# Expert feed-forward stage: weights read in place from the resident expert table instead of through per-block copies on the Vector engine

A Trainium2 kernel in raw Bass, reviewed for correctness before it was run.

## The reference

~~~python
import numpy as np
import jax
import jax.numpy as jnp
def _softmax(x, axis=-1):
    return jax.nn.softmax(x, axis=axis)
def _gelu(x):
    return jax.nn.gelu(x, approximate=True)
def _silu(x):
    return jax.nn.silu(x)
def _sigmoid(x):
    return jax.nn.sigmoid(x)
def _layernorm(x, axis=-1, eps=1e-05):
    m = jnp.mean(x, axis=axis, keepdims=True)
    v = jnp.var(x, axis=axis, keepdims=True)
    return (x - m) / jnp.sqrt(v + eps)
def _scatter_add(tgt, idx, src, axis=0):
    return tgt.at[idx].add(src)
def _segment_sum(src, seg, n):
    return jax.ops.segment_sum(src, seg, n)
kernel_name = 'mk_gnn_ffn_d1_gnn_r8_f9ee32'
def setup_inputs(seed: int=0):
    np.random.seed(seed)
    _w = jnp.asarray
    def _rec_inputs():
        import jax
        import jax.numpy as jnp
        _gk = jax.random.key(seed)
        x = -0.0003713 + 1 * jax.random.normal(jax.random.fold_in(_gk, 1), (6250, 256), jnp.float32)
        src = jax.random.randint(jax.random.fold_in(_gk, 2), (200000,), 0, 6250, jnp.int32)
        dst = jnp.minimum((6250 * jax.random.uniform(jax.random.fold_in(_gk, 3), (200000,)) ** 2.0).astype(jnp.int32), 49999)
        _o = jnp.argsort(dst, stable=True)
        src = src[_o]
        dst = dst[_o]
        edge_type_16 = jax.random.randint(jax.random.fold_in(_gk, 12), (200000,), 0, 16, jnp.int32)
        return (x, src, dst, edge_type_16)
    x, src, dst, edge_type_16 = _rec_inputs()
    def _L0_gnn_setup():
        import jax, jax.numpy as jnp
        import numpy as np
        N_NODES = 6250
        N_EDGES = 100000
        HDIM = 256
        NUMRELS = 16
        def _gru_cell(x, h, w_ih, w_hh, b_ih, b_hh):
            gi = x @ w_ih.T + b_ih
            gh = h @ w_hh.T + b_hh
            i_r, i_z, i_n = jnp.split(gi, 3, axis=-1)
            h_r, h_z, h_n = jnp.split(gh, 3, axis=-1)
            r = jax.nn.sigmoid(i_r + h_r)
            z = jax.nn.sigmoid(i_z + h_z)
            n = jnp.tanh(i_n + r * h_n)
            return (1.0 - z) * n + z * h
        key = jax.random.key(seed)
        ks = jax.random.split(key, 9)
        h = jax.random.normal(ks[0], (N_NODES, HDIM), dtype=jnp.float32)
        relvectors = jax.random.normal(ks[1], (NUMRELS, HDIM), dtype=jnp.float32)
        s = 1.0 / np.sqrt(HDIM)
        w_ih = jax.random.uniform(ks[2], (3 * HDIM, HDIM), minval=-s, maxval=s, dtype=jnp.float32)
        w_hh = jax.random.uniform(ks[3], (3 * HDIM, HDIM), minval=-s, maxval=s, dtype=jnp.float32)
        b_ih = jax.random.uniform(ks[4], (3 * HDIM,), minval=-s, maxval=s, dtype=jnp.float32)
        b_hh = jax.random.uniform(ks[5], (3 * HDIM,), minval=-s, maxval=s, dtype=jnp.float32)
        edge_src = jax.random.randint(ks[6], (N_EDGES,), 0, N_NODES, dtype=jnp.int32)
        edge_dst = jax.random.randint(ks[7], (N_EDGES,), 0, N_NODES, dtype=jnp.int32)
        edge_rel = jax.random.randint(ks[8], (N_EDGES,), 0, NUMRELS, dtype=jnp.int32)
        return {'h': h, 'relvectors': relvectors, 'w_ih': w_ih, 'w_hh': w_hh, 'b_ih': b_ih, 'b_hh': b_hh, 'edge_src': edge_src, 'edge_dst': edge_dst, 'edge_rel': edge_rel}
    _L0_gnn_all = _L0_gnn_setup()
    _L0_gnn_in = {k: v for k, v in _L0_gnn_all.items() if k in ('relvectors', 'w_ih', 'w_hh', 'b_ih', 'b_hh')}
    del _L0_gnn_all
    def _L0_ffn_setup():
        import jax, jax.numpy as jnp
        import numpy as np
        B, S, D, E, H, K = (4, 512, 256, 8, 512, 2)
        key = jax.random.key(seed)
        ks = jax.random.split(key, 6)
        x = jax.random.normal(ks[0], (B, S, D), jnp.float32)
        Wg = jax.random.normal(ks[1], (D, E), jnp.float32) * 0.02
        bg = jnp.zeros((E,), jnp.float32)
        W1 = jax.random.normal(ks[2], (E, D, H), jnp.float32) * 0.02
        b1 = jnp.zeros((E, H), jnp.float32)
        W2 = jax.random.normal(ks[3], (E, H, D), jnp.float32) * 0.02
        b2 = jnp.zeros((E, D), jnp.float32)
        return {'x': x, 'Wg': Wg, 'bg': bg, 'W1': W1, 'b1': b1, 'W2': W2, 'b2': b2}
    _L0_ffn_all = _L0_ffn_setup()
    _L0_ffn_in = {k: v for k, v in _L0_ffn_all.items() if k in ('Wg', 'bg', 'W1', 'b1', 'W2', 'b2')}
    del _L0_ffn_all
    return {'x': x, 'src': src, 'dst': dst, 'edge_type_16': edge_type_16, 'L0_gnn_relvectors': _L0_gnn_in['relvectors'], 'L0_gnn_w_ih': _L0_gnn_in['w_ih'], 'L0_gnn_w_hh': _L0_gnn_in['w_hh'], 'L0_gnn_b_ih': _L0_gnn_in['b_ih'], 'L0_gnn_b_hh': _L0_gnn_in['b_hh'], 'L0_ffn_Wg': _L0_ffn_in['Wg'], 'L0_ffn_bg': _L0_ffn_in['bg'], 'L0_ffn_W1': _L0_ffn_in['W1'], 'L0_ffn_b1': _L0_ffn_in['b1'], 'L0_ffn_W2': _L0_ffn_in['W2'], 'L0_ffn_b2': _L0_ffn_in['b2']}
def reference(x, src, dst, edge_type_16, L0_gnn_relvectors, L0_gnn_w_ih, L0_gnn_w_hh, L0_gnn_b_ih, L0_gnn_b_hh, L0_ffn_Wg, L0_ffn_bg, L0_ffn_W1, L0_ffn_b1, L0_ffn_W2, L0_ffn_b2):
    import jax
    import jax.numpy as jnp
    def _L0_gnn_ref(h, relvectors, w_ih, w_hh, b_ih, b_hh, edge_src, edge_dst, edge_rel):
        import jax, jax.numpy as jnp
        import numpy as np
        N_NODES = 6250
        N_EDGES = 100000
        HDIM = 256
        NUMRELS = 16
        def _gru_cell(x, h, w_ih, w_hh, b_ih, b_hh):
            gi = x @ w_ih.T + b_ih
            gh = h @ w_hh.T + b_hh
            i_r, i_z, i_n = jnp.split(gi, 3, axis=-1)
            h_r, h_z, h_n = jnp.split(gh, 3, axis=-1)
            r = jax.nn.sigmoid(i_r + h_r)
            z = jax.nn.sigmoid(i_z + h_z)
            n = jnp.tanh(i_n + r * h_n)
            return (1.0 - z) * n + z * h
        msg = h[edge_src] + relvectors[edge_rel]
        red = jax.ops.segment_sum(msg, edge_dst, num_segments=h.shape[0])
        return _gru_cell(red, h, w_ih, w_hh, b_ih, b_hh)
    def _L0_ffn_ref(x, Wg, bg, W1, b1, W2, b2):
        import jax, jax.numpy as jnp
        import numpy as np
        B, S, D, E, H, K = (4, 512, 256, 8, 512, 2)
        Bv, Sv, Dv = x.shape
        gate_scores = x @ Wg + bg
        _, idx = jax.lax.top_k(gate_scores, K)
        mask = jax.nn.one_hot(idx, E, dtype=x.dtype).sum(axis=-2)
        xf = x.reshape(-1, Dv)
        mf = mask.reshape(-1, E)
        h = jax.nn.gelu(jnp.einsum('td,edh->teh', xf, W1) + b1[None], approximate=False)
        y = jnp.einsum('teh,ehd->ted', h, W2) + b2[None]
        out = jnp.einsum('ted,te->td', y, mf)
        return out.reshape(Bv, Sv, Dv)
    x = x + _L0_gnn_ref(_layernorm(x, axis=-1), L0_gnn_relvectors, L0_gnn_w_ih, L0_gnn_w_hh, L0_gnn_b_ih, L0_gnn_b_hh, src, dst, edge_type_16)
    x = x + _L0_ffn_ref(_layernorm(x, axis=-1)[None], L0_ffn_Wg, L0_ffn_bg, L0_ffn_W1, L0_ffn_b1, L0_ffn_W2, L0_ffn_b2)[0]
    return x
_drawn_inputs = setup_inputs
def setup_inputs(seed=0):
    import zlib
    import numpy as np
    out = dict(_drawn_inputs(seed))
    spreads = {'L0_ffn_bg': (0.0, 0.1), 'L0_ffn_b1': (0.0, 0.374), 'L0_ffn_b2': (0.0, 0.1)}
    factors = {'L0_gnn_b_ih': 6.475, 'L0_gnn_b_hh': 7.141}
    for name, (base, spread) in spreads.items():
        noise = np.random.default_rng([zlib.crc32(name.encode()), seed]).standard_normal(out[name].shape)
        drawn = base * np.exp(spread * noise) if base else spread * noise
        out[name] = jnp.asarray(drawn.astype(out[name].dtype))
    for name, factor in factors.items():
        out[name] = (out[name] * factor).astype(out[name].dtype)
    return out
~~~

## The kernel before

This version passed the check below.

Parts that the change does not touch are left out, as marked.

~~~python
from contextlib import ExitStack
from math import ceil, floor, sqrt
import numpy as np
import concourse.bass as bass
from concourse import mybir
F32 = mybir.dt.float32
BF16 = mybir.dt.bfloat16
F16 = mybir.dt.float16
F32R = mybir.dt.float32r
I32 = mybir.dt.int32
I16 = mybir.dt.int16
U8 = mybir.dt.uint8
U32 = mybir.dt.uint32
ALU = mybir.AluOpType
ACT = mybir.ActivationFunctionType
AX = mybir.AxisListType.X
ds = bass.ds
N, D, E, R = 6250, 256, 200000, 16
NE, H = 8, 512
KT = D // 128
HS = H // 128
EPS = 1e-5
UP = 2048.0
DOWN = 1.0 / UP
BIG = 1.0e6
CH = 128
GC = 4
GE = GC * CH
GROUPS = 392
RT = -(-GROUPS // 128)
WIN = 48
STEP_G = 2
SC = STEP_G * GC
PARTS = 3
PD = 2 * D
HEAD = 212
FOUR = 76
TWO = 148
NS = (GROUPS - HEAD) // STEP_G
RING_S = 2
RING_G = RING_S * STEP_G
IDXR = 8
LEAD = 4
STEPS = GROUPS // STEP_G
HI = 49
HIS = HI + 1
AW = 8
BATCH = 128 // AW
BUFS = 8
SUB = 125
T = 2 * SUB
TILES = N // T
LN_ROWS = 48
LN_J = 8
LN_CH = LN_ROWS // LN_J
LN_REST = N - 128 * LN_ROWS
XB = 4
HALVES = 2 * NS
FREE_FROM = HALVES - 14
SPACE = 6
SLACK = 2000
BOUNDARY = int(N * (GE * HEAD / E) ** 2) // T
HEADC = T * (BOUNDARY + 1) + AW
LIVE = 4 * T
LAPS = (N - 1) // LIVE
RING0 = HEADC
ACOLS = HEADC + LIVE + WIN
BANDS = 5
BT = TILES // BANDS
BW = -(-BT * T // WIN)
assert BW * WIN <= ACOLS and HEAD % 2 == 0
TB = 256
RS = 6528
BLOCKS = (2 * N + NE * (TB - 1)) // TB
XR = 6
PADS = TB
WCH = 1024
WJOBS = 16
# ... lines 79 to 85 left out
GROUPED = edge_groups()
BATCHES = -(-len(GROUPED) // BATCH)
# ... lines 88 to 119 left out
HALF_OF, PIECE_AT, ADDED_AT, ORDER, BEGIN = plan()
ENDS = max(BEGIN[-1] + 11, HALVES + 1)
FREE_TILE = min(i for i in range(TILES) if BEGIN[i] > ADDED_AT[-1])
# ... lines 123 to 133 left out
BASES = 4 * (HEAD - TWO) + 2 * (TWO - FOUR) + FOUR + GROUPS - HEAD
TAIL_BASE = BASES - (GROUPS - HEAD)
# ... lines 136 to 145 left out
NCOL = 7 * RT + LAPS + 2
NROWC = 128
def shape_constants():
    ident = np.eye(128, dtype=np.float32)
    ramp = np.tile(np.concatenate([np.arange(WIN), np.arange(R)]).astype(np.float32), (128, 1))
    iota = np.tile(np.arange(HI * AW).astype(np.float16), (128, 1))
# ... lines 152 to 157 left out
    cols += [np.tile(np.float32(LIVE) * np.arange(1, LAPS + 1, dtype=np.float32), (128, 1))]
    cols += [(np.arange(128)[:, None] + SUB * np.arange(2)[None, :]).astype(np.float32)]
    cols = np.concatenate(cols, axis=1).astype(np.float32)
    tri = np.concatenate([np.triu(np.ones((128, 128)), 1), np.ones((128, 128))], axis=1).astype(np.float16)
    rows = np.concatenate([RS * np.arange(NE), np.tril(np.ones((NE, NE))).ravel(), np.arange(BLOCKS)]).astype(np.float32)
    assert len(rows) == NROWC
    pad = np.zeros((128, 2, D + 1), np.int32)
    pad[:, :, D] = N + np.arange(128)[:, None] + 128 * np.arange(2)[None, :]
    assert cols.shape[1] == NCOL
    cols = np.concatenate([cols, np.tile(rows, (128, 1)), pad.reshape(128, -1).view(np.float32)], axis=1)
    return ident, ramp, np.ascontiguousarray(cols), np.concatenate([iota, tri], axis=1)
def gnn_ffn_kernel(nc, x, src, dst, etype, rel, w_ih, w_hh, b_ih, b_hh, Wg, bg, W1, b1, W2, b2,
                   c_ident, c_ramp, c_cols, c_half, out):
    h_dram = nc.dram_tensor("h_table", [N, PD], F16).ap()
    w_dram = nc.dram_tensor("w_parts", [NE, 128, 4 * WCH], F16).ap()
    base_dram = nc.dram_tensor("base_table", [RT * 128 * GC], I32).ap()
    xs_dram = nc.dram_tensor("expert_rows", [NE * RS + TB, D + 1], F32).ap()
    out_dram = nc.dram_tensor("out_rows", [N + PADS, D], F32).ap()
    with ExitStack() as ctx:
        def sb(name, shape, dt=F32):
            return ctx.enter_context(nc.sbuf_tensor(name, shape, dt))
        def sem(name):
            return ctx.enter_context(nc.semaphore(name))
        ident = sb("ident", [128, 128])
        ident16 = sb("ident16", [128, 128], F16)
        ramp = sb("ramp", [128, WIN + R])
        iota = sb("iota", [128, HI * AW], F16)
        cols = sb("cols", [128, NCOL])
        lo_lim, hi_lim, w_less, is_two, is_four, lap_row, off_row = [cols[:, n * RT:(n + 1) * RT] for n in range(7)]
        laps = cols[:, 7 * RT:7 * RT + LAPS]
        tok = cols[:, 7 * RT + LAPS:7 * RT + LAPS + 2]
        tri = sb("tri", [128, 256], F16)
        rowc = sb("rowc", [128, NROWC])
        rels = sb("rels", [R, PARTS, D], BF16)
# ... lines 192 to 196 left out
        half_rz = sb("half_rz", [128, 4])
        b1c = bias[:, 0:32].rearrange("p (e s) -> p e s", e=NE)
        bihc = bias[:, 32:38]
        bhhc = bias[:, 38:44]
# ... lines 201 to 209 left out
        zero = sb("zero", [128, 1])
        src_t = sb("src_t", [128, GROUPS * GC], I16)
        dst_t = sb("dst_t", [128, GROUPS * GC], I16)
        typ_t = sb("typ_t", [128, GROUPS * GC], U8)
        base_i = sb("base_i", [1, BASES], I32)
# ... lines 215 to 217 left out
        flag = sb("flag", [1, 1], I32)
        carry = sb("carry", [128, NE])
        st = sb("st", [128, LN_J, 6])
        mv = sb("mv", [128, 2, LN_J, 2])
        var = sb("var", [128, 2, LN_J])
        std = sb("std", [128, 2, LN_J])
        rstd = sb("rstd", [128, 2, LN_J])
        nmr = sb("nmr", [128, 2, LN_J])
        idx = sb("idx", [128, IDXR, SC], I32)
        onehot = sb("onehot", [128, 2, SC, WIN], F16)
        onetype = sb("onetype", [128, 2, SC, R], F16)
        cts = sb("cts", [R, STEP_G * WIN], F16)
        ramp_w = sb("ramp_w", [128, WIN])
        with ExitStack() as third:
            def late(name, shape, dt=F32):
                return third.enter_context(nc.sbuf_tensor(name, shape, dt))
            w_all = late("w_all", [128, NE, 4 * WCH], F16)
            late("w_gap", [128, (HI * PD + 2 * HIS * 128 - NE * 4 * WCH) // 2])
            w1cur = late("w1cur", [128, 2, 2, KT, H], F16)
            w2cur = late("w2cur", [128, 2, 2, HS, D], F16)
            xrows = late("xrows", [128, XR, 2, D + 1])
            gT = late("gT", [128, 2, HS, TB])
            gh = late("gh", [128, 2, HS, TB], F16)
            gl = late("gl", [128, 2, HS, TB], F16)
            xh = late("xh", [128, 2, KT, TB], F16)
            xl = late("xl", [128, 2, KT, TB], F16)
            yo = late("yo", [128, 2, 2, D])
            b2bc = late("b2bc", [128, NE, D])
            b1cur = late("b1cur", [128, 2, HS])
            le = late("le", [1, BLOCKS, NE])
            len_ = late("len", [1, BLOCKS, NE])
            brow = late("brow", [1, 6, BLOCKS])
            tab = late("tab", [1, 2 * BLOCKS + NE], I32)
            nb = late("nb", [1, 8 * NE])
            nb_i = late("nb_i", [1, 2 * NE], I32)
        with ExitStack() as first:
            def early(name, shape, dt=F32):
                return first.enter_context(nc.sbuf_tensor(name, shape, dt))
            early("h_place", [128, HI * PD], F16)
            nat = early("nat", [128, 3, RT, GE])
            tmin = early("tmin", [128, GE])
# ... lines 259 to 270 left out
            base4 = early("base4", [128, RT, GC])
        hs = sb("hs", [128, HI, PD], F16)
        amat = sb("amat", [128, 2, HIS, 128], F16)
        ring = sb("ring", [128, RING_G, GC, PD], F16)
        h_in = sb("h_in", [SUB, 2, PD], F16)
        h_h = sb("h_h", [128, KT, T], F32R)
        h_l = sb("h_l", [128, KT, T], F32R)
# ... lines 278 to 283 left out
        xrow = sb("xrow", [SUB, 2, 2, D + 1])
        x2h = sb("x2h", [128, KT, T], F16)
        x2l = sb("x2l", [128, KT, T], F16)
        raw = sb("raw", [128, WCH])
        parts = sb("parts", [128, 2, WCH], F16)
        scores = sb("scores", [SUB, 2, NE])
        top = sb("top", [SUB, 2, 8])
        topi = sb("topi", [SUB, 2, 8], U32)
        topf = sb("topf", [SUB, 2, 8])
        m12 = sb("m12", [SUB, 2, 2, NE])
        mask = sb("mask", [SUB, 2, NE], F16)
        pos = sb("pos", [SUB, 2, NE])
        prod = sb("prod", [SUB, 2, 2, NE])
        slot_f = sb("slot_f", [SUB, 4])
        slots = sb("slots", [SUB, 2, 4], I32)
        lone = sb("lone", [128, BUFS, 128], F16)
        cone = sb("cone", [128, BUFS, HI * AW], F16)
        wone = sb("wone", [128, 2, SC, AW], F16)
        tone = sb("tone", [128, 2, SC, R], F16)
        slo_i = sb("slo_i", [128, HEAD * GC], I16)
        slo = sb("slo", [128, HEAD * GC])
        comb = sb("comb", [128, HEAD * GC])
# ... lines 306 to 309 left out
        whh_l = sb("whh_l", [128, KT, 3 * D], F32R)
        pads = c_cols[:, NCOL + NROWC:].rearrange("p (j q) -> p j q", j=2)
        nat_i = nat[:, :, :, :].bitcast(I32)
        rel_raw = oT[:, :, :].rearrange("p k t -> p (k t)")[0:R, 0:D]
        rel_rest = rT[:, :, :].rearrange("p k t -> p (k t)")[0:R, 0:D]
        P = [ctx.enter_context(nc.psum_tensor(f"P{b}", [128, 512], F32)) for b in range(8)]
        names = """
            s_const s_ones s_pads s_wnat s_weights s_rel s_ln_var s_ln_std s_ln_coef s_ln_h s_part1 s_rest1 s_natf
            s_viol s_violb s_natd s_base s_based s_tr s_dst_out s_tr_out s_flag s_bias s_zero s_small s_init
            s_head
            idx_ready onehots counts_done cts_ready agg_done acc_added
            a_ready a_used a_windows a_group a_moved a_cons a_added
            g_idx g_type g_onehot g_counts g_cts g_agg g_half g_added g_ramp
            h_loaded x_loaded x_stored h_trans hT_ready h_l_ready red_ready hn_done hn_ready r_done r_ready rhn_ready
            z_done z_ready in_done pre_n n_ready gru_ready gru_trans x1_ready var_ready std_ready x2n_ready x2_trans
            x2h_ready x2l_ready scores_done mask_ready ranks_done slots_ready
            raw_loaded w_maxed w_tops w_trans w_diag w_spread w_scales w_high w_low w_stored w_loaded
            head_free tab_ready pads_written late_loaded
            tx_done xh_ready xl_ready w1_ready w2_ready l1_done gelu_done g_high g_low l2_done y_out y_added
            out_written dve_chain late_chain
        """.split()
        (s_const, s_ones, s_pads, s_wnat, s_weights, s_rel, s_ln_var, s_ln_std, s_ln_coef, s_ln_h, s_part1, s_rest1, s_natf,
         s_viol, s_violb, s_natd, s_base, s_based, s_tr, s_dst_out, s_tr_out, s_flag, s_bias, s_zero, s_small, s_init,
         s_head,
         idx_ready, onehots, counts_done, cts_ready, agg_done, acc_added,
         a_ready, a_used, a_windows, a_group, a_moved, a_cons, a_added,
         g_idx, g_type, g_onehot, g_counts, g_cts, g_agg, g_half, g_added, g_ramp,
         h_loaded, x_loaded, x_stored, h_trans, hT_ready, h_l_ready, red_ready, hn_done, hn_ready, r_done, r_ready, rhn_ready,
         z_done, z_ready, in_done, pre_n, n_ready, gru_ready, gru_trans, x1_ready, var_ready, std_ready, x2n_ready, x2_trans,
         x2h_ready, x2l_ready, scores_done, mask_ready, ranks_done, slots_ready,
         raw_loaded, w_maxed, w_tops, w_trans, w_diag, w_spread, w_scales, w_high, w_low, w_stored, w_loaded,
         head_free, tab_ready, pads_written, late_loaded,
         tx_done, xh_ready, xl_ready, w1_ready, w2_ready, l1_done, gelu_done, g_high, g_low, l2_done, y_out, y_added,
         out_written, dve_chain, late_chain) = [sem(n) for n in names]
        s_nat = [sem(f"s_nat{n}") for n in range(3)]
        s_xc = [sem(f"s_xc{c}") for c in range(XB)]
        s_hst = [sem(f"s_hst{c}") for c in range(LN_CH + 1)]
        gathered = [sem(f"gathered{r}") for r in range(RING_G)]
        scattered = [sem(f"scattered{n}") for n in range(2)]
        x_in = [sem(f"x_in{n}") for n in range(XR)]
        def table_whole(eng):
            for c in range(LN_CH + 1):
                eng.wait_ge(s_hst[c], 16)
        def chunk_rows(c):
            return (128, LN_J) if c < LN_CH else (LN_REST, 1)
        def paths(eng, fast, general):
            eng.wait_ge(s_flag, 1)
            bad = eng.value_load(flag[0:1, 0:1], min_val=0, max_val=4 * RT * GC * 128)
            with eng.If(bad < 1):
                fast()
            with eng.Else():
                general()
            eng.end_ifs()
        def in_tail(t):
            return RING0 + (T * t) % LIVE
        def pass1_at(h):
            return h - 1 if 1 <= h <= WJOBS else None
        block = ctx.enter_context(nc.Block())
        @block.sync
        def _(sp):
# ... lines 370 to 376 left out
            load_chunk(1)
            for to, a in ((ident, c_ident), (ramp, c_ramp), (iota, c_half[:, 0:HI * AW]), (cols, c_cols[:, 0:NCOL])):
                sp.dma_start(to[:, :], a).then_inc(s_const, 16)
            rows = RT - 1
            whole = E // GE - rows * 128
# ... lines 382 to 401 left out
            for j in range(2):
                sp.dma_start(bgb[:, j * NE:(j + 1) * NE], bg.rearrange("(a e) -> a e", a=1).to_broadcast([128, NE])).then_inc(s_weights, 16)
            for to, a in ((tri, c_half[:, HI * AW:HI * AW + 256]), (rowc, c_cols[:, NCOL:NCOL + NROWC])):
                sp.dma_start(to[:, :], a).then_inc(s_weights, 16)
            for c in range(LN_CH + 1):
                sp.wait_ge(s_rest1, c + 1)
# ... lines 408 to 447 left out
            for i in range(TILES):
# ... lines 449 to 458 left out
                if i == FREE_TILE:
                    sp.wait_ge(head_free, 1)
                    sp.wait_ge(w_stored, 16 * WJOBS)
                    for e in range(NE):
                        sp.dma_start(w_all[:, e, :], w_dram[e]).then_inc(w_loaded, 16)
                sp.wait_ge(x1_ready, i + 1)
                sp.dma_start(node_rows(out_dram, i), x1[:, :, :]).then_inc(x_stored, 16)
# ... lines 466 to 470 left out
                if i + 1 < TILES:
                    sp.wait_ge(x2n_ready, i + 1)
                    sp.wait_ge(x_stored, 16 * (i + 1))
                    sp.dma_start(x1[:, :, :], node_rows(x, i + 1)).then_inc(x_loaded, 16)
            sp.wait_ge(tab_ready, 1)
            for e in range(NE):
                at = sp.value_load(tab[0:1, 2 * BLOCKS + e:2 * BLOCKS + e + 1], min_val=0, max_val=NE * RS - TB)
# ... lines 478 to 486 left out
            for b in range(BLOCKS):
                if b >= XR:
                    sp.wait_ge(y_added, 32 * (b - XR + 1))
                at = sp.value_load(tab[0:1, b:b + 1], min_val=0, max_val=NE * RS)
                sp.dma_start(xrows[:, b % XR, :, :], xs_dram[ds(at, TB), :].rearrange("(j p) q -> p j q", p=128)).then_inc(x_in[b % XR], 16)
            sp.wait_ge(y_added, 32 * BLOCKS)
            flat_out = out.rearrange("n d -> (n d)").rearrange("(a m) -> a m", m=1000)
            flat_rows = out_dram[0:N, :].rearrange("n d -> (n d)").rearrange("(a m) -> a m", m=1000)
# ... lines 495 to 497 left out
        def _(pool):
# ... lines 499 to 548 left out
            for b in range(BLOCKS):
                pool.wait_ge(y_out, b + 1)
                if b:
                    pool.wait_ge(y_added, 32 * b)
                for j in range(2):
                    nc.gpsimd.indirect_dma_start(
                        out=out_dram, out_offset=bass.IndirectOffsetOnAxis(ap=xrows[:, b % XR, j, D:D + 1].bitcast(I32), axis=0),
                        in_=yo[:, b % 2, j, :], in_offset=None, compute_op=ALU.add).then_inc(y_added, 16)
        @block.scalar
        def _(act):
# ... lines 559 to 686 left out
            def high_rows(b):
                act.wait_ge(tx_done, b + 1)
                if b >= 2:
                    act.wait_ge(l1_done, 2 * (b - 1))
                nc.scalar.activation(xh[:, b % 2, :, :].rearrange("p k t -> p (k t)"), P[5][:, :], ACT.Copy).then_inc(xh_ready, 1)
            def gelu(b):
                if b >= 2:
                    act.wait_ge(l2_done, b - 1)
                for q in range(2):
                    p = 2 * b + q
                    act.wait_ge(l1_done, p + 1)
                    for s in (2 * q, 2 * q + 1):
                        ins = nc.scalar.activation(gT[:, b % 2, s, :], P[2 + p % 3][:, (s % 2) * TB:(s % 2 + 1) * TB], ACT.Gelu,
                                                   bias=b1cur[:, b % 2, s:s + 1], scale=z_down)
                    ins.then_inc(gelu_done, 1)
                    act.wait_ge(gelu_done, p + 1)
                    nc.scalar.activation(gh[:, b % 2, 2 * q:2 * q + 2, :], gT[:, b % 2, 2 * q:2 * q + 2, :], ACT.Copy,
                                         scale=g_up).then_inc(g_high, 1)
            high_rows(0)
            high_rows(1)
# ... lines 707 to 713 left out
        def _(dve):
# ... lines 715 to 757 left out
            def bases():
# ... lines 759 to 784 left out
                link(nc.vector.tensor_scalar(base_, base_, ok[:, 0:1], None, ALU.mult))
                nc.vector.tensor_tensor(chunks, chunks, base_.unsqueeze(2).to_broadcast([128, RT * GC, CH]), ALU.subtract).then_inc(s_natd, 1)
            def targets():
                for r in range(RT):
# ... lines 789 to 835 left out
            def build(n):
# ... lines 837 to 840 left out
                nc.vector.tensor_tensor(onetype[:, n % 2, :, :],
                                        typ_t[:, col:col + SC].unsqueeze(2).to_broadcast([128, SC, R]),
                                        ramp[:, WIN:WIN + R].unsqueeze(1).to_broadcast([128, SC, R]), ALU.is_equal).then_inc(onehots, 1)
            def add_sums(n, g):
                at = dve.value_load(base_i[0:1, TAIL_BASE + STEP_G * n + g:TAIL_BASE + STEP_G * n + g + 1], min_val=RING0, max_val=RING0 + LIVE - 1)
# ... lines 846 to 857 left out
            def head_windows(pair):
# ... lines 859 to 865 left out
                nc.vector.tensor_tensor(tone[:, pair % 2, :, :],
                                        typ_t[:, col:col + SC].unsqueeze(2).to_broadcast([128, SC, R]),
                                        ramp[:, WIN:WIN + R].unsqueeze(1).to_broadcast([128, SC, R]), ALU.is_equal).then_inc(a_windows, 1)
            def head_build(g):
                row, c, k = GROUPED[g]
# ... lines 871 to 1071 left out
            def general():
# ... lines 1073 to 1080 left out
                for b in range(BANDS):
                    with dve.Fori(0, STEPS // RING_S) as q:
                        dve.nop(nofuse=True)
                        nc.vector.tensor_copy(idx[:, 0:RING_S, :].rearrange("p r c -> p (r c)"),
                                              src_t[:, ds(q * (RING_S * SC), RING_S * SC)]).then_inc(g_idx, 1)
                        with dve.Fori(0, RING_S) as r:
                            s = q * RING_S + r
                            nc.vector.tensor_tensor(onetype[:, 0, :, :],
                                                    typ_t[:, ds(s * SC, SC)].unsqueeze(2).to_broadcast([128, SC, R]),
                                                    ramp[:, WIN:WIN + R].unsqueeze(1).to_broadcast([128, SC, R]), ALU.is_equal).then_inc(g_type, 1)
                            with dve.Fori(0, BW) as w:
                                v = (b * STEPS + s) * BW + w
                                moved = (b * STEPS + s) * (BW + 1) + w + (b + 1)
                                dve.wait_ge(g_ramp, moved)
                                nc.vector.tensor_tensor(onehot[:, 0, :, :],
                                                        dst_t[:, ds(s * SC, SC)].unsqueeze(2).to_broadcast([128, SC, WIN]),
                                                        ramp_w[:, :].unsqueeze(1).to_broadcast([128, SC, WIN]), ALU.is_equal).then_inc(g_onehot, 1)
                                dve.wait_ge(g_onehot, v + 1)
                                nc.vector.tensor_scalar_add(ramp_w[:, :], ramp_w[:, :], float(WIN)).then_inc(g_ramp, 1)
                                dve.wait_ge(g_agg, v + 1)
                                win = acc[:, :, ds(w * WIN, WIN)]
                                for g in range(STEP_G):
                                    if g:
# ... lines 1104 to 1126 left out
            paths(dve, fast, general)
            late = [0]
            def after(ins):
                late[0] += 1
                ins.then_inc(late_chain, 1)
                dve.wait_ge(late_chain, late[0])
            def tables():
                first, lower, blocks = rowc[0:1, 0:NE], rowc[0:1, NE:NE + NE * NE], rowc[0:1, NE + NE * NE:NROWC]
# ... lines 1135 to 1137 left out
                wide = len_[:, 0:NE, :]
                nc.vector.tensor_copy(tab[:, 2 * BLOCKS:2 * BLOCKS + NE], carry[0:1, :])
                after(nc.vector.tensor_tensor(n_e, carry[0:1, :], first, ALU.subtract))
                after(nc.vector.tensor_scalar_add(nb_i[:, 0:NE], n_e, float(TB - 1)))
                after(nc.vector.tensor_scalar(nb_i[:, NE:2 * NE], nb_i[:, 0:NE], 8, None, ALU.logical_shift_right))
                after(nc.vector.tensor_copy(n_b, nb_i[:, NE:2 * NE]))
                after(nc.vector.tensor_tensor(wide, lower, n_b.unsqueeze(1).to_broadcast([1, NE, NE]), ALU.mult))
                after(nc.vector.tensor_reduce(cum, wide, AX, ALU.add))
                shape = [1, BLOCKS, NE]
                after(nc.vector.tensor_tensor(le[:, :, :], cum.unsqueeze(1).to_broadcast(shape), blocks.unsqueeze(2).to_broadcast(shape), ALU.is_le))
                after(nc.vector.tensor_tensor(len_[:, :, :], le[:, :, :], n_b.unsqueeze(1).to_broadcast(shape), ALU.mult))
                of, before, live, rest, row, which = [brow[:, n, :] for n in range(6)]
                nc.vector.tensor_reduce(of, le[:, :, :], AX, ALU.add)
                after(nc.vector.tensor_reduce(before, len_[:, :, :], AX, ALU.add))
                nc.vector.tensor_scalar(live, of, float(NE) - 0.5, float(TB), ALU.is_lt, ALU.mult)
                nc.vector.tensor_scalar(which, of, float(NE - 1), None, ALU.min)
                after(nc.vector.tensor_tensor(rest, blocks, before, ALU.subtract))
                after(nc.vector.tensor_tensor(rest, rest, live, ALU.mult))
                nc.vector.tensor_copy(tab[:, BLOCKS:2 * BLOCKS], which)
                after(nc.vector.scalar_tensor_tensor(row, of, float(RS), rest, ALU.mult, ALU.add))
                nc.vector.tensor_copy(tab[:, 0:BLOCKS], row).then_inc(tab_ready, 1)
                dve.wait_ge(tab_ready, 1)
            which = [None] * BLOCKS
            def take_w1(b):
                which[b] = dve.value_load(tab[0:1, BLOCKS + b:BLOCKS + b + 1], min_val=0, max_val=NE - 1)
                if b >= 2:
                    dve.wait_ge(l1_done, 2 * (b - 1))
                    dve.wait_ge(gelu_done, 2 * (b - 1))
                nc.vector.tensor_copy(b1cur[:, b % 2, :].unsqueeze(1), b1c[:, ds(which[b], 1), :])
                nc.vector.tensor_copy(w1cur[:, b % 2, :, :, :].rearrange("p a k h -> p (a k h)").unsqueeze(1).bitcast(I16),
                                      w_all[:, ds(which[b], 1), 0:2 * WCH].bitcast(I16)).then_inc(w1_ready, 1)
            def take_w2(b):
                if b >= 2:
                    dve.wait_ge(l2_done, b - 1)
                nc.vector.tensor_copy(w2cur[:, b % 2, :, :, :].rearrange("p a s d -> p (a s d)").unsqueeze(1).bitcast(I16),
                                      w_all[:, ds(which[b], 1), 2 * WCH:4 * WCH].bitcast(I16)).then_inc(w2_ready, 1)
            def low_rows(b):
                dve.wait_ge(xh_ready, b + 1)
                nc.vector.tensor_tensor(xl[:, b % 2, :, :].rearrange("p k t -> p (k t)"), P[5][:, :],
                                        xh[:, b % 2, :, :].rearrange("p k t -> p (k t)"), ALU.subtract).then_inc(xl_ready, 1)
            def low_g(b):
                for q in range(2):
                    dve.wait_ge(g_high, 2 * b + q + 1)
                    nc.vector.scalar_tensor_tensor(gl[:, b % 2, 2 * q:2 * q + 2, :], gT[:, b % 2, 2 * q:2 * q + 2, :], g_up,
                                                   gh[:, b % 2, 2 * q:2 * q + 2, :], ALU.mult, ALU.subtract).then_inc(g_low, 1)
            def give(b):
                dve.wait_ge(l2_done, b + 1)
                if b >= 2:
                    dve.wait_ge(y_added, 32 * (b - 1))
                nc.vector.scalar_tensor_tensor(yo[:, b % 2, :, :], P[6 + b % 2][:, :].rearrange("p (j d) -> p j d", j=2), y_down,
                                               b2bc[:, ds(which[b], 1), :].to_broadcast([128, 2, D]), ALU.mult, ALU.add).then_inc(y_out, 1)
            tables()
            dve.wait_ge(w_loaded, 16 * NE)
            take_w1(0)
            take_w1(1)
            take_w2(0)
            take_w2(1)
            dve.wait_ge(late_loaded, 16)
            low_rows(0)
            low_rows(1)
            low_g(0)
            for b in range(BLOCKS):
                if b + 2 < BLOCKS:
                    low_rows(b + 2)
                    take_w1(b + 2)
                if b + 1 < BLOCKS:
                    low_g(b + 1)
                give(b)
                if b + 2 < BLOCKS:
                    take_w2(b + 2)
        @block.tensor
        def _(pe):
            pe.wait_ge(s_ones, 1)
            pe.wait_ge(s_viol, 1)
            nc.tensor.matmul(P[0][:, 0:1], ones[:, :], vsum[:, :], start=True, stop=True).then_inc(s_violb, 1)
            q = 0
            def bank_free(q):
                if q >= 4:
                    pe.wait_ge(s_dst_out if q < 4 + RT else s_tr_out, q - 3 if q < 4 + RT else q - 3 - RT)
            pe.wait_ge(s_natd, 1)
            for n in range(3):
                if n:
                    pe.wait_ge(s_natf, n)
                for r in range(RT):
                    bank_free(q)
                    for j in range(GC):
                        ins = nc.tensor.transpose(P[2 + q % 4][:, j * 128:(j + 1) * 128], nat[:, n, r, j * 128:(j + 1) * 128], ident[:, :])
                    ins.then_inc(s_tr, 1)
                    q += 1
            pe.wait_ge(s_wnat, 16 * 5)
            for n in range(2):
                for m in range(3):
# ... lines 1230 to 1232 left out
                    for k in range(KT):
                        for b in range(2):
                            at = k * 256 + b * 128
                            ins = nc.tensor.transpose(P[(6, 7, 2, 3, 4, 5)[wq]][:, at:at + 128], wnat[:, n, 2 * m + b, k * 128:(k + 1) * 128], ident[:, :])
                    ins.then_inc(s_tr, 1)
                    q += 1
            nc.tensor.transpose(P[1][:, 0:44], bias_rows[:, :], ident[0:44, 0:44]).then_inc(s_bias, 1)
            pe.wait_ge(s_tr_out, q - RT)
            def products(r, k, g):
                for f in range(KT):
                    to = P[g][:, f * WIN:(f + 1) * WIN]
                    for part in range(2):
                        at = part * D + f * 128
                        for j in range(GC):
                            nc.tensor.matmul(to, ring[:, r * STEP_G + g, j, at:at + 128], onehot[:, k, g * GC + j, :],
                                             start=(part == 0 and j == 0), stop=False)
                    for part in range(PARTS):
                        ins = nc.tensor.matmul(to, rels[:, part, f * 128:(f + 1) * 128], cts[:, g * WIN:(g + 1) * WIN],
                                               start=False, stop=(part == PARTS - 1))
                return ins
            def relation_counts(k):
                for g in range(STEP_G):
                    to = P[0][0:R, 256 + g * WIN:256 + (g + 1) * WIN]
                    for j in range(GC):
                        ins = nc.tensor.matmul(to, onetype[:, k, g * GC + j, :],
                                               onehot[:, k, g * GC + j, :], start=(j == 0), stop=(j == GC - 1))
                return ins
            def sums(n, g):
                if g == 0:
# ... lines 1262 to 1272 left out
            def head_group(g):
                row, c, k = GROUPED[g]
                pair = HEAD // 2 - 1 - row // 2
                at = GC * (row % 2) + c
                to = P[2 + g % 2]
                if g >= 2:
                    pe.wait_ge(a_moved, g - 1)
# ... lines 1280 to 1306 left out
            def transpose_h(i):
# ... lines 1308 to 1316 left out
                ins.then_inc(h_trans, 1)
            def gate(to_bank, row, which):
                halves = {"h": ((whh_h, h_h), (whh_h, h_l), (whh_l, h_h)),
                          "x": ((wih_h, red_h), (wih_h, red_l), (wih_l, red_h))}
# ... lines 1321 to 1373 left out
            def weight_transpose():
                pe.wait_ge(w_tops, 1)
                nc.tensor.transpose(P[5][0:3, 0:128], wtops[:, :], ident[:, :]).then_inc(w_trans, 1)
            def weight_spread():
                pe.wait_ge(w_diag, 1)
                nc.tensor.matmul(P[5][:, 0:3], ones3[:, :], wdiag[:, :], start=True, stop=True).then_inc(w_spread, 1)
            def fast():
                pe.wait_ge(s_small, 1)
# ... lines 1382 to 1445 left out
                        gate_z(i)
                        transpose_gru(i)
                        transpose_x2(i)
                        score(i)
                        rank(i)
                pe.nop(nofuse=True).then_inc(head_free, 1)
            paths(pe, fast, general)
            def turn(b):
                pe.wait_ge(x_in[b % XR], 16 * (b // XR + 1))
                if b:
                    pe.wait_ge(xl_ready, b)
                else:
                    pe.wait_ge(slots_ready, TILES)
                for k in range(KT):
                    for j in range(2):
                        at = k * TB + j * 128
                        ins = nc.tensor.transpose(P[5][:, at:at + 128], xrows[:, b % XR, j, k * 128:(k + 1) * 128], ident[:, :])
                ins.then_inc(tx_done, 1)
            def layer1(b):
                pe.wait_ge(xl_ready, b + 1)
                pe.wait_ge(w1_ready, b + 1)
                for s in range(HS):
                    p = 2 * b + s // 2
                    if s % 2 == 0 and p >= 3:
                        pe.wait_ge(gelu_done, p - 2)
                    to = P[2 + p % 3][:, (s % 2) * TB:(s % 2 + 1) * TB]
                    ops = [(a, v, k) for k in range(KT) for a, v in ((0, xh), (0, xl), (1, xh))]
                    for n, (a, v, k) in enumerate(ops):
                        ins = nc.tensor.matmul(to, w1cur[:, b % 2, a, k, s * 128:(s + 1) * 128], v[:, b % 2, k, :],
                                               start=(n == 0), stop=(n == len(ops) - 1))
                    if s % 2:
                        ins.then_inc(l1_done, 1)
            def layer2(b):
                if b >= 2:
                    pe.wait_ge(y_out, b - 1)
                pe.wait_ge(g_low, 2 * (b + 1))
                pe.wait_ge(w2_ready, b + 1)
                for j in range(2):
                    to = P[6 + b % 2][:, j * D:(j + 1) * D]
                    ops = [(a, w, s) for s in range(HS) for a, w in ((gh, 0), (gh, 1), (gl, 0))]
                    for n, (a, w, s) in enumerate(ops):
                        ins = nc.tensor.matmul(to, a[:, b % 2, s, j * 128:(j + 1) * 128], w2cur[:, b % 2, w, s, :],
                                               start=(n == 0), stop=(n == len(ops) - 1))
                ins.then_inc(l2_done, 1)
            turn(0)
            turn(1)
            layer1(0)
            for b in range(BLOCKS):
                if b + 2 < BLOCKS:
                    turn(b + 2)
                if b + 1 < BLOCKS:
                    layer1(b + 1)
                layer2(b)
_INS = ["x", "src", "dst", "edge_type_16", "L0_gnn_relvectors", "L0_gnn_w_ih", "L0_gnn_w_hh", "L0_gnn_b_ih",
        "L0_gnn_b_hh", "L0_ffn_Wg", "L0_ffn_bg", "L0_ffn_W1", "L0_ffn_b1", "L0_ffn_W2", "L0_ffn_b2"]
def kernel(**inputs):
    import numpy as _np
    import concourse.bacc as _bacc
    from concourse import mybir as _mybir
    from concourse.bass_utils import run_bass_kernel_spmd as _run
    nc = _bacc.Bacc("TRN2", target_bir_lowering=False, num_devices=1)
    arrays, args = {}, []
    named = [(n, _np.ascontiguousarray(inputs[n])) for n in _INS]
    named += list(zip(("c_ident", "c_ramp", "c_cols", "c_where"), shape_constants()))
    for name, a in named:
        arrays[f"in_{name}_dram"] = a
        args.append(nc.dram_tensor(f"in_{name}_dram", a.shape, _mybir.dt.from_np(a.dtype), kind="ExternalInput").ap())
    out = nc.dram_tensor("out_0_dram", (N, D), _mybir.dt.float32, kind="ExternalOutput").ap()
    gnn_ffn_kernel(nc, *args, out)
    r = _run(nc, [arrays], core_ids=[0])
    return r.results[0]["out_0_dram"]
~~~

## The change

The block loop of the mixture-of-experts stage used to copy each block's expert weights from `w_all` into the double-buffered `w1cur` and `w2cur` before the matmuls. This version drops both buffers and `w2_ready`. The tensor engine loads the block's expert number from `tab` into a register and addresses `w_all` directly with `ds(which[b] * (4 * WCH) + at, size)`. The Vector engine then copies only the small bias row `b1cur`, and 16 KiB per partition of late buffers goes away.

~~~diff
--- before.py
+++ after.py
@@ -232,10 +232,8 @@
             def late(name, shape, dt=F32):
                 return third.enter_context(nc.sbuf_tensor(name, shape, dt))
             w_all = late("w_all", [128, NE, 4 * WCH], F16)
             late("w_gap", [128, (HI * PD + 2 * HIS * 128 - NE * 4 * WCH) // 2])
-            w1cur = late("w1cur", [128, 2, 2, KT, H], F16)
-            w2cur = late("w2cur", [128, 2, 2, HS, D], F16)
             xrows = late("xrows", [128, XR, 2, D + 1])
             gT = late("gT", [128, 2, HS, TB])
             gh = late("gh", [128, 2, HS, TB], F16)
             gl = late("gl", [128, 2, HS, TB], F16)
@@ -324,9 +322,9 @@
             z_done z_ready in_done pre_n n_ready gru_ready gru_trans x1_ready var_ready std_ready x2n_ready x2_trans
             x2h_ready x2l_ready scores_done mask_ready ranks_done slots_ready
             raw_loaded w_maxed w_tops w_trans w_diag w_spread w_scales w_high w_low w_stored w_loaded
             head_free tab_ready pads_written late_loaded
-            tx_done xh_ready xl_ready w1_ready w2_ready l1_done gelu_done g_high g_low l2_done y_out y_added
+            tx_done xh_ready xl_ready w1_ready l1_done gelu_done g_high g_low l2_done y_out y_added
             out_written dve_chain late_chain
         """.split()
         (s_const, s_ones, s_pads, s_wnat, s_weights, s_rel, s_ln_var, s_ln_std, s_ln_coef, s_ln_h, s_part1, s_rest1, s_natf,
          s_viol, s_violb, s_natd, s_base, s_based, s_tr, s_dst_out, s_tr_out, s_flag, s_bias, s_zero, s_small, s_init,
@@ -338,9 +336,9 @@
          z_done, z_ready, in_done, pre_n, n_ready, gru_ready, gru_trans, x1_ready, var_ready, std_ready, x2n_ready, x2_trans,
          x2h_ready, x2l_ready, scores_done, mask_ready, ranks_done, slots_ready,
          raw_loaded, w_maxed, w_tops, w_trans, w_diag, w_spread, w_scales, w_high, w_low, w_stored, w_loaded,
          head_free, tab_ready, pads_written, late_loaded,
-         tx_done, xh_ready, xl_ready, w1_ready, w2_ready, l1_done, gelu_done, g_high, g_low, l2_done, y_out, y_added,
+         tx_done, xh_ready, xl_ready, w1_ready, l1_done, gelu_done, g_high, g_low, l2_done, y_out, y_added,
          out_written, dve_chain, late_chain) = [sem(n) for n in names]
         s_nat = [sem(f"s_nat{n}") for n in range(3)]
         s_xc = [sem(f"s_xc{c}") for c in range(XB)]
         s_hst = [sem(f"s_hst{c}") for c in range(LN_CH + 1)]
@@ -1160,18 +1158,10 @@
             which = [None] * BLOCKS
             def take_w1(b):
                 which[b] = dve.value_load(tab[0:1, BLOCKS + b:BLOCKS + b + 1], min_val=0, max_val=NE - 1)
                 if b >= 2:
-                    dve.wait_ge(l1_done, 2 * (b - 1))
                     dve.wait_ge(gelu_done, 2 * (b - 1))
-                nc.vector.tensor_copy(b1cur[:, b % 2, :].unsqueeze(1), b1c[:, ds(which[b], 1), :])
-                nc.vector.tensor_copy(w1cur[:, b % 2, :, :, :].rearrange("p a k h -> p (a k h)").unsqueeze(1).bitcast(I16),
-                                      w_all[:, ds(which[b], 1), 0:2 * WCH].bitcast(I16)).then_inc(w1_ready, 1)
-            def take_w2(b):
-                if b >= 2:
-                    dve.wait_ge(l2_done, b - 1)
-                nc.vector.tensor_copy(w2cur[:, b % 2, :, :, :].rearrange("p a s d -> p (a s d)").unsqueeze(1).bitcast(I16),
-                                      w_all[:, ds(which[b], 1), 2 * WCH:4 * WCH].bitcast(I16)).then_inc(w2_ready, 1)
+                nc.vector.tensor_copy(b1cur[:, b % 2, :].unsqueeze(1), b1c[:, ds(which[b], 1), :]).then_inc(w1_ready, 1)
             def low_rows(b):
                 dve.wait_ge(xh_ready, b + 1)
                 nc.vector.tensor_tensor(xl[:, b % 2, :, :].rearrange("p k t -> p (k t)"), P[5][:, :],
                                         xh[:, b % 2, :, :].rearrange("p k t -> p (k t)"), ALU.subtract).then_inc(xl_ready, 1)
@@ -1186,13 +1176,10 @@
                     dve.wait_ge(y_added, 32 * (b - 1))
                 nc.vector.scalar_tensor_tensor(yo[:, b % 2, :, :], P[6 + b % 2][:, :].rearrange("p (j d) -> p j d", j=2), y_down,
                                                b2bc[:, ds(which[b], 1), :].to_broadcast([128, 2, D]), ALU.mult, ALU.add).then_inc(y_out, 1)
             tables()
-            dve.wait_ge(w_loaded, 16 * NE)
             take_w1(0)
             take_w1(1)
-            take_w2(0)
-            take_w2(1)
             dve.wait_ge(late_loaded, 16)
             low_rows(0)
             low_rows(1)
             low_g(0)
@@ -1202,10 +1189,8 @@
                     take_w1(b + 2)
                 if b + 1 < BLOCKS:
                     low_g(b + 1)
                 give(b)
-                if b + 2 < BLOCKS:
-                    take_w2(b + 2)
         @block.tensor
         def _(pe):
             pe.wait_ge(s_ones, 1)
             pe.wait_ge(s_viol, 1)
@@ -1460,9 +1445,14 @@
                     for j in range(2):
                         at = k * TB + j * 128
                         ins = nc.tensor.transpose(P[5][:, at:at + 128], xrows[:, b % XR, j, k * 128:(k + 1) * 128], ident[:, :])
                 ins.then_inc(tx_done, 1)
+            which = [None] * BLOCKS
+            flat_w = w_all[:, :, :].rearrange("p e n -> p (e n)")
+            def weights(b, at, size):
+                return flat_w[:, ds(which[b] * (4 * WCH) + at, size)]
             def layer1(b):
+                which[b] = pe.value_load(tab[0:1, BLOCKS + b:BLOCKS + b + 1], min_val=0, max_val=NE - 1)
                 pe.wait_ge(xl_ready, b + 1)
                 pe.wait_ge(w1_ready, b + 1)
                 for s in range(HS):
                     p = 2 * b + s // 2
@@ -1470,24 +1460,25 @@
                         pe.wait_ge(gelu_done, p - 2)
                     to = P[2 + p % 3][:, (s % 2) * TB:(s % 2 + 1) * TB]
                     ops = [(a, v, k) for k in range(KT) for a, v in ((0, xh), (0, xl), (1, xh))]
                     for n, (a, v, k) in enumerate(ops):
-                        ins = nc.tensor.matmul(to, w1cur[:, b % 2, a, k, s * 128:(s + 1) * 128], v[:, b % 2, k, :],
+                        ins = nc.tensor.matmul(to, weights(b, a * WCH + k * H + s * 128, 128), v[:, b % 2, k, :],
                                                start=(n == 0), stop=(n == len(ops) - 1))
                     if s % 2:
                         ins.then_inc(l1_done, 1)
             def layer2(b):
                 if b >= 2:
                     pe.wait_ge(y_out, b - 1)
                 pe.wait_ge(g_low, 2 * (b + 1))
-                pe.wait_ge(w2_ready, b + 1)
                 for j in range(2):
                     to = P[6 + b % 2][:, j * D:(j + 1) * D]
                     ops = [(a, w, s) for s in range(HS) for a, w in ((gh, 0), (gh, 1), (gl, 0))]
                     for n, (a, w, s) in enumerate(ops):
-                        ins = nc.tensor.matmul(to, a[:, b % 2, s, j * 128:(j + 1) * 128], w2cur[:, b % 2, w, s, :],
+                        ins = nc.tensor.matmul(to, a[:, b % 2, s, j * 128:(j + 1) * 128], weights(b, (2 + w) * WCH + s * D, D),
                                                start=(n == 0), stop=(n == len(ops) - 1))
                 ins.then_inc(l2_done, 1)
+            pe.wait_ge(tab_ready, 1)
+            pe.wait_ge(w_loaded, 16 * NE)
             turn(0)
             turn(1)
             layer1(0)
             for b in range(BLOCKS):
~~~

## The check

The check is the build for the chip, then a run in the instruction-level simulator with its race detector on. The run must end, and the outputs must be finite and agree with the reference within bounds. The ways it can end:

A. it passes
B. a data race: two accesses to the same memory (SBUF, PSUM or DRAM) that nothing orders, a PSUM bank conflict among them
C. a semaphore race: a wait that different increments can meet, or an increment or clear that is not ordered with a wait and can change what the wait sees
D. deadlock or hang: instructions wait on each other for ever, whether the build finds the cycle, the simulator stops, or the run times out
E. NaN or inf turns up in an output or on the way
F. wrong values: finite, but they differ from the reference by more than the check allows
G. a read of memory that was never written or still holds another tile's data, or an access out of bounds
H. the build refuses the kernel: no space, an operand or instruction that the hardware rules do not allow, or a check of the builder such as low-precision accumulation
I. the chip stops the program with an error

## The review, before the run

**Addressing.** `w1cur` was `[a, k, h]`, so its offset is a·1024 + k·512 + s·128, which matches `a * WCH + k * H + s * 128`. `w2cur` was `[w, s, d]`, which matches `(2 + w) * WCH + s * D`. The largest access ends at 7·4096 + 3840 + 256 = 32768, exactly the row. Layouts and dtypes are safe.

**Loads before use.** The tensor engine waits `tab_ready` 1 and `w_loaded` 16·8 = 128, the full total, before `turn(0)`. `tables()` needs nothing later from the tensor engine, so there is no cycle. `value_load` on this engine is already used by `paths`. At most two expert registers are live.

**Removed waits.**
- `b1cur` reuse waits `gelu_done` 2(b-1), which covers both halves of block b-2. ScalarE reads `b1cur` only after `l1_done`, which follows `w1_ready`.
- `xl` reuse is covered through `xh_ready`, because `high_rows` waits `l1_done` 2(b-1).
- `gl` reuse is covered through `g_high`, because `gelu` waits `l2_done` b-1.
- Banks 2-4, 5, 6 and 7 keep their waits. `w_all` is never rewritten.

**The overlay.** This is the place that deserves the least trust. The late buffers share addresses with the main-phase buffers allocated from `hs` onward. `w_gap` makes `w_all` plus `w_gap` end exactly where `hs` and `amat` end: 75776 bytes per partition from the overlay's start. The removed `w1cur` and `w2cur` took 8192 + 8192 = 16384 bytes, exactly the size of `ring`. Every later buffer now moves down by 16384 bytes.

New positions, counted by the sizes alone:

| buffer | bytes |
|---|---|
| `xrows` | 75776–88112 |
| `gT` | –96304 |
| `gh`, `gl`, `xh`, `xl` | –108592 |
| `yo` | –112688 |
| `b2bc` | –120880 |
| `b1cur` | –120912 |
| `le`, `len` | –124496 |
| `brow` | –125840 |
| `tab`, `nb`, `nb_i` | –126640 |

On the main side, counted the same way, `h_l` ends at 98208. Six lines are hidden before `xrow`. They most likely hold `red_h`, `red_l`, `rT`, a z tile, `oT` and `x1`, about 12 KB. That puts `xrow` near 110256–114368, `parts` near 120464–124560 and `slots` near 125184–125216. `slots` falls inside the `tables()` scratch for any hidden total from about 7.7 KB to 13.5 KB.

Before the change the same scratch lay, counted the same way, at 137296–143024. That is mostly over `slo` and `comb`, which are dead long before the end. Now it covers `slots`, with `brow`'s `rest` row the likely victim on partition 0.

**Who orders that write.** For the last tile (24, buffer 0), the Vector engine writes `slots` and raises `slots_ready`. GpSimd then issues indirect scatters that read `slots` as row indices and signal `scattered[0]`. The Vector engine goes straight from `paths(dve, fast, general)` into `tables()`, whose visible lines wait only on `late_chain` and, at the very end, on `tab_ready`. For earlier tiles, buffer reuse presumably waits on `scattered`, but after tile 24 nothing reuses the buffer. The write to `brow`, or to `len_` for another hidden total, is therefore unordered with the scatter's index read. The Trainium skill's page "DMA: Bandwidth & Descriptors" gives the completion semaphore as the ordering available, and no visible line of `tables()` waits on one.

The old layout needed no such wait. Three lines of `tables()` are hidden; names for `n_e`, `n_b` and `cum` must be there, and a wait on `scattered` is possible but unlikely.

**A second exposure.** `b2bc` at about 112688–120880 now reaches into the second `xrow` buffer, the source of tile 23's scatter. It is safe only if SP waits for the scatters before loading `b2bc`, and that line is hidden.

**Moves that look safe.** `xrows` over `ring` is loaded after `tab_ready`. `gT`, `gh`, `gl`, `xh`, `xl` and `yo` are all written downstream of `x_in`, and the old `gT` already overlapped `x1` and `xrow`. The `le` and `len` overlap with `parts` is ordered through SP's `w_stored` wait and the later `x_loaded`.

Numerics are unchanged: same products in the same order.

Chances: A 0.24, B 0.62, C 0.01, D 0.02, E 0.01, F 0.03, G 0.02, H 0.04, I 0.01

Forecast: B

## The result

The version failed with a data race.

~~~text
RaceCondition: Single-core race (core 0)
WRITE(brow) without proper synchronization with prior op READ(slots) that updates scattered0 to 784, but this WRITE only waited on scattered0 >= 768.
Prior Instruction I-4131 :  PL DMACopy out=[dt.float32@expert_rows_set:[[257, 52480], [1, 257]]] in=[dt.float32@xrow_set:[[1028, 125], [1, 257]], dt.int32@slots_set:[[8, 125], [1, 1]], R[Pool_last_index_4129]] queue=qPoolDynamic mode=Copy oob_is_err=True cce_op=AluOpType.bypass single_packet=False ant_dge_precooked=False  update:S[scattered0]+=16
Current Instruction I-26190 : DVE TensorTensor out=[dt.float32@brow_set+168:[[336, 1], [1, 56]]] in=[dt.float32@rowc_set+72:[[128, 1], [1, 56]], dt.float32@brow_set+56:[[336, 1], [1, 56]]] op=AluOpType.subtract  update:S[late_chain]++1
~~~

## The repair

A later version passed the same check. Against the failing version:

~~~diff
--- before.py
+++ after.py
@@ -227,18 +227,19 @@
         onehot = sb("onehot", [128, 2, SC, WIN], F16)
         onetype = sb("onetype", [128, 2, SC, R], F16)
         cts = sb("cts", [R, STEP_G * WIN], F16)
         ramp_w = sb("ramp_w", [128, WIN])
         with ExitStack() as third:
             def late(name, shape, dt=F32):
                 return third.enter_context(nc.sbuf_tensor(name, shape, dt))
             w_all = late("w_all", [128, NE, 4 * WCH], F16)
             late("w_gap", [128, (HI * PD + 2 * HIS * 128 - NE * 4 * WCH) // 2])
+            late("w_gap2", [128, 4 * WCH])
             xrows = late("xrows", [128, XR, 2, D + 1])
             gT = late("gT", [128, 2, HS, TB])
             gh = late("gh", [128, 2, HS, TB], F16)
             gl = late("gl", [128, 2, HS, TB], F16)
             xh = late("xh", [128, 2, KT, TB], F16)
             xl = late("xl", [128, 2, KT, TB], F16)
             yo = late("yo", [128, 2, 2, D])
             b2bc = late("b2bc", [128, NE, D])
             b1cur = late("b1cur", [128, 2, HS])
~~~

## Why

**The fault.** Two deleted lines moved Vector-engine scratch onto memory that a GpSimd DMA could still be reading.

`w1cur` held 2·2·2·512 = 4096 F16 values per partition, and `w2cur` held 2·2·4·256 = 4096. Together they took 8192 + 8192 = 16384 bytes. They stood between `w_gap` and `xrows` in the `late` stack. That stack is an overlay: its buffers reuse the addresses of the buffers allocated from `hs` onward. With the two lines gone, every later buffer in the stack, `brow` among them, starts 16384 bytes lower and lies over different main-phase buffers.

**The write.** The message gives `dt.float32@brow_set+168:[[336, 1], [1, 56]]`. `brow` is `[1, 6, BLOCKS]` with `BLOCKS` = (12500 + 2040) // 256 = 56, so 168 = 3·56 is row 3, named `rest`. The input `rowc_set+72` is `blocks`, since NE + NE·NE = 72. The input `brow_set+56` is `before`. The instruction is therefore `after(nc.vector.tensor_tensor(rest, blocks, before, ALU.subtract))` in `tables()`.

**The read.** It belongs to a GpSimd indirect DMA that copies `xrow` rows into `expert_rows` and takes its row indices from `slots`. It raises `scattered0` to 784, while the Vector engine had waited only for 768.

The index pattern covers 125 partitions, one index each, so a tile's four slot columns fit four scatters of 16, which is 64 per tile. On that count 768 is twelve tiles. `slots` is double-buffered and `TILES` is 25, so buffer 0 serves thirteen tiles, 0 to 24. The update to 784 is then the first scatter of tile 24. The scatter lines are left out, so four per tile is inferred from these numbers.

**Order of events.** The Vector engine writes the last tile's `slots`, and GpSimd starts scatters that read them. The Vector engine leaves `paths(dve, fast, general)` and enters `tables()`, whose visible waits before the reported write are on `late_chain` alone. It writes `rest` over bytes of `slots` while the first scatter may still be reading. Earlier reuse of buffer 0 had waited for earlier scatters, and nothing reuses it after tile 24.

**The repair.** The only line shown is `late("w_gap2", [128, 4 * WCH])`. It is 4096 F32 values, 16384 bytes per partition, exactly what was removed. Every later `late` buffer returns to the address it had in the version that passed.

This cures the fault, because `brow` no longer shares the reported bytes with `slots`. It adds no ordering: `tables()` is unchanged, and its scratch is clear of that read only because of where it lies. The price is the 16 KiB per partition that the change had freed.

**What had no part in it.** The direct reads through `weights(b, ...)`, the register load in `layer1`, the dropped `w2_ready`, and the dropped `l1_done` wait in `take_w1` all stay in the version that passed.

Another cure for the reported race, not run, would be for the Vector engine to wait for the final totals of both `scattered` semaphores before `tables()` writes anything. On the count above, `scattered[0]` ends at 832.

**Not settled.** No run prints addresses, so the exact `rest` elements that met `slots` are unknown. The output shows one race. Whether other moved buffers, such as `b2bc` over `xrow`, also raced is not shown.

## On a chip

Yes, it could: the Trainium skill's page "DMA: Bandwidth & Descriptors" gives the completion semaphore as the ordering a kernel author has, and the Vector engine did not wait for this one. `brow` has one partition, so an early write would put float bits in place of slot indices on partition 0 for the last tile, and a row scattered by such an index could go to a wrong or out-of-range place in `expert_rows`. No chip run is shown, so how often the write would win is open.

## The review in hindsight

The review was right, down to the buffer, the row and the engine pair. The deciding step was to treat two deleted allocations as a move: "Every later buffer now moves down by 16384 bytes", followed by a position table for the late buffers and estimated positions for the main-phase ones.

The second step asked who orders the new overlap: "For earlier tiles, buffer reuse presumably waits on `scattered`, but after tile 24 nothing reuses the buffer." The message shows just that, a wait for 768 against an update to 784.

The six hidden lines were handled by a range of totals instead of one guess, and the estimate within it picked the `rest` row, which the message names. The claim that the scratch formerly lay mostly over the dead `slo` and `comb` rests on the same estimate and is confirmed only so far as the old layout passed. The second exposure, `b2bc` over `xrow`, is left open by the run.

## What to carry to other kernels

In a kernel that overlays buffers of two phases, deleting or resizing one allocation can move every later one in that stack. Recompute the overlaps, and for each new pair find the wait that orders the last use of the old buffer before the first write of the new. Look hardest at the last trip through each buffer of a double-buffered loop, because a reuse wait covers the earlier trips but not that one. Treat a DMA's index operand as in use until its completion semaphore says otherwise, like its data.
